# A change to a kernel

A Trainium2 kernel in raw Bass. Each change is traced through the code before it is run; then its result is given, and at the end why.

## The inputs

The reference program's inputs, by name, type and shape:

~~~text
x: float32 [32, 112, 256]
ctx_768: float32 [32, 375, 192]
L0_xattn_Wq: float32 [256, 1024]
L0_xattn_Wkv: float32 [192, 2048]
L0_xattn_Wproj: float32 [1024, 256]
L0_xattn_bproj: float32 [256]
L0_ffn_gate_w: float32 [256, 8]
L0_ffn_gate_up_w: float32 [8, 256, 1024]
L0_ffn_down_w: float32 [8, 512, 256]
~~~

## The kernel

This version passes the check below. Parts that the changes do not touch are left out, as marked.

~~~python
from contextlib import ExitStack
import numpy as np
import concourse.bass as bass
from concourse import mybir
from concourse.alu_op_type import AluOpType as ALU
F32 = mybir.dt.float32
F32R = mybir.dt.float32r
BF16 = mybir.dt.bfloat16
I32 = mybir.dt.int32
U32 = mybir.dt.uint32
ACT = mybir.ActivationFunctionType
AX = mybir.AxisListType
B, LQ, C = 32, 112, 256
LKV, CTX = 375, 192
H, DK = 16, 64
HD = H * DK
P = 128
NP = B // 2
KT, KR = 3, LKV // 3
LKE = LKV + 1
NJ = HD // P
HB = H // 2
# ... lines 23 to 28 stand in the diff
assert CAP == TOK
STRIDE = CAP + P
NT = (2 * TOK + E * (P - 1)) // P
# ... lines 32 to 37 stand in the diff
        out += [("xT", 0), ("xT", 1)]
    if step % 2 == 1:
        out.append(("K", step // 2))
        if odd:
            out.append(("q", step // 2))
    if step in (2, 4, 6):
        out.append(("V", (1, step // 2 - 1)))
    if step in (10, 12, 14):
# ... lines 46 to 56 left out
class Ahead:
    def __init__(self, i):
        self.items = START if i is None else LAST if isinstance(i, int) and i == NP - 1 else PAIR
        k = 0 if i is None else i
        base = 0 if i is None else 1
        self.first = i is None
# ... lines 63 to 84 left out
def known(v):
    return isinstance(v, int)
def there(v, end):
    return not known(v) or 0 <= v < end
def over_pairs(eng, body, first=1, end=NP - 1, tail=True):
# ... lines 90 to 97 left out
def over_tiles(body_of, eng):
    body_of(0)
    with eng.Fori(1, NT // 4) as i:
        body_of(i)
    body_of(NT // 4)
def row_at(t, b):
    return t[:, b, :] if known(b) else t[:, bass.ds(b, 1), :].rearrange("p o k -> p (o k)")
def dram_at(t, b):
# ... lines 106 to 113 stand in the diff
        stack.enter_context(nc.sbuf_tensor("arena", [P, size // 4], F32))
        place = {"at": base + 64}
        def sb(name, shape, dt):
            bytes_ = int(np.prod(shape[1:])) * (2 if dt == BF16 else 4)
            t = nc.alloc_sbuf_tensor_at(name, shape, dt, offset=place["at"])
            place["at"] += (bytes_ + 31) // 32 * 32
            assert place["at"] <= base + size, name
            return t
        def sem(name):
            return stack.enter_context(nc.semaphore(name))
        ident = sb("ident", [P, P], F32)
        before = sb("before", [LQ, LQ], BF16)
        ones = sb("ones", [LQ, P], BF16)
        iota_e = sb("iota_e", [P, E], F32)
        le_mask = sb("le_mask", [P, E, E], F32)
# ... lines 129 to 144 stand in the diff
        WqH = sb("WqH", [P, 2, HD], F32R)
        WqL = sb("WqL", [P, 2, HD], F32R)
        WkvH = sb("WkvH", [P, 2 * HD], F32R)
# ... lines 148 to 157 stand in the diff
        yB = sb("yB", [P, 2, LKE], F32R)
        K_h = sb("K_h", [P, NJ, LKE], F32R)
        K_l = sb("K_l", [P, NJ, LKE], F32R)
        q_h = sb("q_h", [P, NJ, 2 * LQ], F32R)
        q_l = sb("q_l", [P, NJ, 2 * LQ], F32R)
# ... lines 163 to 175 stand in the diff
        stat1 = sb("stat1", [LQ, 2, 6], F32)
        mv1 = sb("mv1", [LQ, 2, 2], F32)
        std1 = sb("std1", [LQ, 2, 2], F32)
# ... lines 179 to 185 stand in the diff
        minus_half = sb("minus_half", [LQ, 2], F32)
        hnT = sb("hnT", [P, 2, LQ], F32)
        neg_top = sb("neg_top", [LQ, 1], F32)
        gates = sb("gates", [LQ, E], F32)
        top = sb("top", [LQ, E], F32)
        top_i = sb("top_i", [LQ, E], U32)
        top_f = sb("top_f", [LQ, 2], F32)
# ... lines 193 to 196 left out
        rank2 = sb("rank2", [LQ, 2], F32)
        bin_row = sb("bin_row", [LQ, 2, 2], I32)
        top_sum = sb("top_sum", [LQ, 1], F32)
        inv_top = sb("inv_top", [LQ, 1], F32)
        part1_end = place["at"]
        wd_at = base + size - E * FJ * C * 4
# ... lines 203 to 219 stand in the diff
        place["at"] = shared_from
        t_cmp = sb("t_cmp", [P, E, CAP // P], F32)
        n_tiles = sb("n_tiles", [P, E], F32)
        t_ee = sb("t_ee", [P, E, E], F32)
        cum = sb("cum", [P, E], F32)
        cum_ex = sb("cum_ex", [P, E], F32)
        t_te = sb("t_te", [P, NT, E], F32)
        t_tc = sb("t_tc", [P, NT, E], F32)
# ... lines 228 to 236 stand in the diff
        down_ps = banks[6:8]
        raw_in = [sem(f"raw_in{k}") for k in range(2)]
        small_in = sem("small_in")
        consts = sem("consts")
        passed = sem("passed")
# ... lines 242 to 251 left out
        pv_made = sem("pv_made")
# ... lines 253 to 257 left out
        st2, ag2, eps2, rs2, hn_done = sem("st2"), sem("ag2"), sem("eps2"), sem("rs2"), sem("hn_done")
        hnT_made, hnT_done = sem("hnT_made"), sem("hnT_done")
        logits_made, top_neg, gates_done = sem("logits_made"), sem("top_neg"), sem("gates_done")
        top_done, topi_done, topf_done = sem("top_done"), sem("topi_done"), sem("topf_done")
        onehot_done, chosen_done = sem("onehot_done"), sem("chosen_done")
# ... lines 263 to 287 stand in the diff
            def load_y(b, slot):
                rows = ctx_in[b:b + 1] if known(b) else ctx_in[bass.ds(b, 1)]
                rows = rows.rearrange("o (k p) c -> p (o k) c", p=KR)
                sp.dma_start(y_sb[:, slot, :, 0:CTX], rows).then_inc(y_in[slot], 16)
                sp.dma_start(y_sb[:, slot, :, CTX:2 * P], rows[:, :, P:CTX]).then_inc(y_in[slot], 16)
            def load_x(pair):
                rows = x[bass.ds(2 * pair, 2)] if not known(pair) else x[2 * pair:2 * pair + 2]
                sp.dma_start(x_sb[:], rows.rearrange("b q c -> q b c")).then_inc(x_in, 16)
            sp.sem_inc(x2_out[1], 16)
# ... lines 297 to 302 left out
            sp.dma_start(gw[:], gate_w.rearrange("(k p) e -> p k e", p=P)).then_inc(small_in, 16)
            sp.dma_start(bias[:], bproj.rearrange("(o c) -> o c", o=1).to_broadcast([LQ, C])).then_inc(small_in, 16)
# ... lines 305 to 311 left out
            sp.wait_ge(xn_done, 2)
# ... lines 313 to 322 stand in the diff
                    sp.wait_ge(w_lo, 4)
                    sp.dma_start(Wgu[:, 0, 1].bitcast(F32),
                                 gate_up_w[0].rearrange("(k p) n -> p k n", p=P)).then_inc(wgu_raw[0], 16)
                    sp.dma_start(Wd[:, early:E].rearrange("p e k n -> p (e k) n"),
                                 down_w[early:E].rearrange("e (k p) n -> p (e k) n", p=P)).then_inc(wd_early, 16)
                for odd in (0, 1):
                    b = 2 * i + odd
                    if there(b, B):
                        if not known(b) or b >= 2:
                            sp.wait_ge(xb_done, b - 1)
                        sp.dma_start(x_res[:, odd, :], dram_at(x, b)).then_inc(xres_in[odd], 16)
# ... lines 334 to 343 left out
            sp.wait_ge(plan, N_PLAN)
            sp.wait_ge(counts_made, B)
            sp.wait_ge(gates_done, B)
            sp.wait_ge(x2_out[0], 16 * NP)
            sp.wait_ge(x2_out[1], 16 * NP + 16)
            sp.wait_ge(scattered[0], 32 * NP)
            sp.wait_ge(scattered[1], 32 * NP)
            sp.wait_ge(pads_out, 16 * E)
            sp.wait_ge(idle_out, 16 * IDLE)
            def load_rows(t, slot):
# ... lines 354 to 392 stand in the diff
            pool.memset(le_mask[:], 1.0).then_inc(consts, 1)
            pool.memset(minus_half[:], -0.5).then_inc(consts, 1)
            pool.memset(running[:], 0.0).then_inc(consts, 1)
            pool.memset(tile_expert[:], 0).then_inc(consts, 1)
            for t in (yA_h, yA_l, yB):
                pool.memset(t[:, :, LKV:LKE].bitcast(F32), 0.0).then_inc(consts, 1)
            pool.iota(iota_e[:], [[1, E]], base=0, channel_multiplier=0,
                      allow_small_or_imprecise_dtypes=True).then_inc(consts, 1)
            pool.iota(iota_tile[:], [[P, CAP // P]], base=0, channel_multiplier=0,
                      allow_small_or_imprecise_dtypes=True).then_inc(consts, 1)
            pool.iota(iota_t[:], [[1, NT]], base=0, channel_multiplier=0,
                      allow_small_or_imprecise_dtypes=True).then_inc(consts, 1)
            pool.iota(iota_p[:], [[STRIDE, E]], base=0, channel_multiplier=1,
                      allow_small_or_imprecise_dtypes=True).then_inc(consts, 1)
# ... lines 407 to 412 stand in the diff
                               pattern=[[1, E], [-1, E]], channel_multiplier=0).then_inc(consts, 1)
            def norm_x(pair):
                pool.wait_ge(ag1, 2 * pair + 2)
                pool.sem_inc(passed, 1)
                pool.tensor_scalar(std1[:, :, 0], mv1[:, :, 1], EPS, None, ALU.add).then_inc(eps1, 1)
# ... lines 418 to 423 left out
                pool.sem_inc(passed, 1)
                for r in range(2):
                    pool.tensor_scalar(xn[:, r, :], x_sb[:, r, :], mv1[:, r, 0:1], std1[:, r, 1:2],
                                       ALU.subtract, ALU.mult).then_inc(xn_done, 1)
# ... lines 428 to 443 stand in the diff
                    if there(b, B):
# ... lines 445 to 448 left out
                            pool.wait_ge(x2_done, b - 1)
# ... lines 450 to 455 stand in the diff
                        pool.tensor_scalar(std2[:, 0:1], mv2[:, 1:2], EPS, None, ALU.add).then_inc(eps2, 1)
                        pool.wait_ge(eps2, b)
                        pool.tensor_tensor(std2[:, 1:2], std2[:, 0:1], minus_half[:, 0:1], ALU.pow).then_inc(rs2, 1)
                        if not known(b) or b >= 3:
# ... lines 460 to 495 stand in the diff
                act.wait_ge(raw_in[slot], 16 * loads)
                nc.scalar.mul(dst, raw[:, slot, :], scale).then_inc(w_hi, 1)
            def evacuate(a, k):
                odd, step, kind, arg = a.items[k]
                src = A_ps[a.bank(k)]
                act.wait_ge(made, a.made(k))
                if kind == "V":
                    half, t = arg
                    nc.scalar.copy(V[:, t, half * 512:half * 512 + 512], src[0:KR, :]).then_inc(v_done, 1)
# ... lines 505 to 526 left out
            def pair(i):
                a = Ahead(i) if there(i, NP) else None
                for odd in (0, 1):
                    b = 2 * i + odd
                    for s in range(H):
# ... lines 532 to 536 left out
                        if there(g, B * H):
# ... lines 538 to 540 left out
                            nc.scalar.activation(prob[:, s % 2, :], S_ps[s % 2][0:LQ, 0:LKV], ACT.Exp,
                                                 bias=neg_max[:, s % 2:s % 2 + 1],
# ... lines 543 to 545 left out
                        if s % 2 == 1 and there(g - 1, B * H):
                            act.wait_ge(probT_made, g)
# ... lines 548 to 553 stand in the diff
                            act.wait_ge(OT_made, n + 1)
                            nc.scalar.copy(OT_h[:, 4 * half:4 * half + 4, :].rearrange("p j q -> p (j q)"),
                                           C_ps[:, 0:4 * LQ]).then_inc(OT_hi, 1)
                        for k in items[1:]:
                            evacuate(a, k)
                        if s == 13 and there(b - 1, B):
# ... lines 560 to 565 stand in the diff
            act.wait_ge(x2_out[0], 16 * NP)
# ... lines 567 to 578 stand in the diff
            hi_of_rows(0, 0)
            def four_tiles(i):
                for k in range(4):
                    t = 4 * i + k
                    if there(t, NT):
                        act.wait_ge(gate_made, t + 1)
                        if not known(t) or t >= 1:
                            act.wait_ge(hid_done, t)
                        nc.scalar.activation(silu[:], gate_ps[k % 2][:], ACT.Silu).then_inc(silu_done, 1)
                    if there(t + 1, NT):
                        hi_of_rows(t + 1, (k + 1) % 2)
                    if there(t - 1, NT):
# ... lines 591 to 597 stand in the diff
            def norm_x(pair):
# ... lines 599 to 601 left out
                for r in range(2):
                    nc.vector.bn_stats(stat1[:, r, :], x_sb[:, r, :]).then_inc(st1, 1)
                for r in range(2):
                    dve.wait_ge(st1, 2 * pair + 1 + r)
                    dve.sem_inc(passed, 1)
                    nc.vector.bn_aggr(mv1[:, r, :], stat1[:, r, :]).then_inc(ag1, 1)
            def low_part(a, k):
                odd, step, kind, arg = a.items[k]
# ... lines 610 to 649 left out
            def normalise(n, k):
                dve.wait_ge(inv_done, n + 1)
                dve.wait_ge(pv_made, HB * n + HB)
                nc.vector.tensor_tensor(O_sb[:, k * 512:k * 512 + 512].rearrange("p (h d) -> p h d", h=HB),
                                        O_ps[0:LQ, :].rearrange("p (h d) -> p h d", h=HB),
                                        inv_sum[:].unsqueeze(2).to_broadcast([LQ, HB, DK]),
                                        ALU.mult).then_inc(O_done, 1)
            def residual(i, b, slot):
# ... lines 658 to 661 left out
                nc.vector.tensor_tensor(x2[:, slot, :], C_ps[0:LQ, 0:C], x_bias[:, slot, :], ALU.add).then_inc(x2_done, 1)
# ... lines 663 to 670 stand in the diff
                nc.vector.max(top[:], gates[:]).then_inc(top_done, 1)
# ... lines 672 to 678 stand in the diff
                dve.wait_ge(topf_done, b + 1)
                nc.vector.tensor_tensor(onehot[:], iota_e[0:LQ, :].unsqueeze(1).to_broadcast([LQ, 2, E]),
                                        top_f[:].unsqueeze(2).to_broadcast([LQ, 2, E]),
                                        ALU.is_equal).then_inc(onehot_done, 1)
                dve.wait_ge(tsum_done, b + 1)
                nc.vector.reciprocal(inv_top[:], top_sum[:]).then_inc(tinv_done, 1)
# ... lines 685 to 691 stand in the diff
                dve.wait_ge(binat_done, b + 1)
                nc.vector.tensor_tensor(running[:], C_ps[:, E:2 * E], running[:], ALU.add).then_inc(running_done, 1)
                nc.vector.tensor_tensor(picked[:], onehot[:], bin_at[:].unsqueeze(1).to_broadcast([LQ, 2, E]),
                                        ALU.mult).then_inc(picked_done, 1)
                dve.wait_ge(picked_done, b + 1)
                nc.vector.tensor_reduce(rank2[:], picked[:], AX.X, ALU.add).then_inc(rank_done, 1)
# ... lines 698 to 705 stand in the diff
                    b = 2 * i + odd
                    for s in range(H):
                        g = H * b + s
# ... lines 709 to 712 left out
                        if there(g, B * H):
                            dve.wait_ge(scores_made, g + 1)
# ... lines 715 to 721 stand in the diff
                            invert_sums(2 * b, 0)
                        if s == 1 and there(b - 2, B):
                            assign(b - 2, odd)
                        items = a.at(odd, s) if a else []
                        for k in items[:1]:
                            low_part(a, k)
                        if s % 2 == 0 and there(g - 1, B * H):
                            dve.wait_ge(probT_made, g)
                            if not known(g) or g >= 3:
                                dve.wait_ge(pv_made, g - 2)
                            nc.vector.tensor_copy(probT[:, 1, :], PT_ps[1][0:KR, 0:KT * LQ]).then_inc(probT_odd, 1)
                        if s in (3, 11) and there(b - (s == 3), B):
                            half = int(s == 3)
                            dve.wait_ge(OT_hi, 2 * (b - half) + half + 1)
                            nc.vector.tensor_tensor(OT_l[:, 4 * half:4 * half + 4, :].rearrange("p j q -> p (j q)"),
# ... lines 737 to 744 stand in the diff
                        if s == 12 and not odd and (not known(i) or i + 1 < NP):
                            norm_x(i + 1)
                        if there(b - 1, B):
                            if s == 13:
                                dve.wait_ge(logits_made, b)
                                nc.vector.tensor_reduce(neg_top[:], C_ps[0:LQ, 0:E], AX.X, ALU.max,
# ... lines 751 to 757 left out
            def step(ins):
                done[0] += 1
# ... lines 760 to 766 stand in the diff
            step(nc.vector.tensor_reduce(n_tiles[:], t_cmp[:], AX.X, ALU.add))
            step(nc.vector.tensor_tensor(t_ee[:], n_tiles[:].unsqueeze(1).to_broadcast([P, E, E]), le_mask[:], ALU.mult))
            step(nc.vector.tensor_reduce(cum[:], t_ee[:], AX.X, ALU.add))
            step(nc.vector.tensor_tensor(cum_ex[:], cum[:], n_tiles[:], ALU.subtract))
            step(nc.vector.tensor_tensor(t_te[:], cum[:].unsqueeze(1).to_broadcast([P, NT, E]),
                                         iota_t[:].unsqueeze(2).to_broadcast([P, NT, E]), ALU.is_le))
            step(nc.vector.tensor_reduce(e_of[:], t_te[:], AX.X, ALU.add))
            step(nc.vector.tensor_tensor(t_tc[:], t_te[:], cum[:].unsqueeze(1).to_broadcast([P, NT, E]), ALU.mult))
            step(nc.vector.tensor_reduce(prev[:], t_tc[:], AX.X, ALU.max))
            step(nc.vector.tensor_tensor(within[:], iota_t[:], prev[:], ALU.subtract))
# ... lines 777 to 796 stand in the diff
                    if there(t - 1, NT):
                        dve.wait_ge(hidT_made, t)
# ... lines 799 to 825 stand in the diff
            def split_product(dst, pairs):
                todo = [(w, m) for wh, wl, mh, ml in pairs for w, m in ((wh, mh), (wh, ml), (wl, mh))]
                for n, (w, m) in enumerate(todo):
                    last = mm(dst, w, m, start=n == 0, stop=n == len(todo) - 1)
                return last
            def make(a, k, pair):
                odd, step, kind, arg = a.items[k]
# ... lines 833 to 842 left out
                if kind == "yT":
                    slot = 0 if step < 0 else odd
                    pe.wait_ge(y_in[slot], 32 * (1 if a.first else pair + 2))
                    for t in range(KT):
                        last = nc.tensor.transpose(dst[:, t * KR:t * KR + KR], y_sb[:, slot, t, arg * P:arg * P + P],
# ... lines 848 to 915 left out
            def weigh(a, i, odd, s, g):
# ... lines 917 to 927 left out
                for t in range(KT):
                    last = mm(O_ps[0:LQ, head % HB * DK:head % HB * DK + DK], probT[:, k, t * LQ:t * LQ + LQ],
                              V[:, t, head * DK:head * DK + DK], start=t == 0, stop=t == KT - 1)
                last.then_inc(pv_made, 1)
            def turn_O(half):
                for j in range(4):
                    last = nc.tensor.transpose(C_ps[:, j * LQ:j * LQ + LQ],
                                               O_sb[:, (4 * half + j) * P:(4 * half + j) * P + P], ident[0:LQ, 0:LQ])
                last.then_inc(OT_made, 1)
            def after_attention(b, s, odd):
# ... lines 938 to 947 left out
                if s == 5 and there(b - 1, B):
# ... lines 949 to 951 left out
                    split_product(C_ps[0:LQ, 0:C], [(OT_h[:, j, :], OT_l[:, j, :], WpH[:, j, :], WpL[:, j, :])
                                                    for j in range(NJ)]).then_inc(proj_made, 1)
                if s == 8 and there(b - 1, B):
# ... lines 955 to 961 stand in the diff
                    pe.wait_ge(O_done, 2 * b + 1)
# ... lines 963 to 965 left out
                if s == 13 and there(b - 1, B):
# ... lines 967 to 971 left out
                    for t in range(2):
                        last = mm(C_ps[0:LQ, 0:E], hnT[:, t, :], gw[:, t, :], start=t == 0, stop=t == 1)
# ... lines 974 to 995 left out
            def turn_rows(i, t, slot):
                pe.wait_ge(h_in_ld[slot], 16 * (i + 1))
                for j in range(2):
                    last = nc.tensor.transpose(hT_ps[:, j * P:j * P + P], h_in[:, slot, j * P:j * P + P], ident[:])
# ... lines 1000 to 1010 left out
            def four_tiles(i):
                experts = experts_from(i, -1, 4) + experts_from(i, 3, 1)
                for k in range(4):
                    t = 4 * i + k
# ... lines 1015 to 1021 stand in the diff
                    if there(t - 1, NT):
                        pe.wait_ge(hid_done, t)
                        if not known(t) or t >= 2:
                            pe.wait_ge(hidT_done, t - 1)
                        for j in range(FJ):
                            last = nc.tensor.transpose(hidT_ps[:, j * P:j * P + P], hid[:, j * P:j * P + P], ident[:])
                        last.then_inc(hidT_made, 1)
                    if there(t + 1, NT):
                        turn_rows(i if k < 3 else i + 1, t + 1, (k + 1) % 4)
                    if there(t, NT):
                        if not known(t) or t >= 2:
                            pe.wait_ge(hid_done, t - 1)
                        hidden(up_ps[k % 2][:], e, k % 2, 1).then_inc(up_made, 1)
                    if there(t - 1, NT):
                        pe.wait_ge(hidT_done, t)
                        if known(t) and t == 1:
                            pe.wait_ge(wd_early, 16)
                            pe.wait_ge(wd_in, 16)
                        if not known(t) or t >= 3:
                            pe.wait_ge(y_done, t - 2)
                        for j in range(FJ):
                            last = mm(down_ps[(k + 1) % 2][:, 0:C], hidT[:, j, :], Wd[:, experts[k], j, :],
                                      start=j == 0, stop=j == FJ - 1)
                        last.then_inc(down_made, 1)
# ... lines 1046 to 1061 left out
~~~

## The check

Each version is built for the chip and then run in the instruction-level simulator with its race detector on. The run must end, and the outputs must be finite and agree with the reference within bounds. A version can fail by a data race, a semaphore race, a deadlock, NaN or inf, wrong values, a read of memory that it has not written, or a refusal by the build. The simulator fills memory that was never written with NaN and refuses most reads of bytes that still belong to an earlier tile. The race detector takes semaphore waits and drains, with what follows from them, as order. Queue order serves between TensorE's matmuls and transposes, except in the row-tile case below; on another engine it does not order a compute instruction's write after an earlier compute instruction's read, whatever the distance. It also counts as data races, when nothing orders them, two engines on one PSUM bank and 32-partition quadrant, reads included; two matmuls from different row tiles of one tiling mode into one bank and quadrant; and two Pool instructions in which different Q7 cores both read or both write the same 16 partitions, the cores being counted from each operand's start partition. A wait on an engine's compute instruction covers its earlier compute instructions. Most reads of SBUF or PSUM bytes last written under another tensor's name are refused, padding included.

## Change 1, to the kernel above

~~~diff
--- before.py
+++ after.py
@@ -23,6 +23,7 @@
 CT = CTX - P
 EPS = 1e-5
 SCALE = DK ** -0.5
+G = 4
 E, FF = 8, 512
 TOK = B * LQ
 CAP = TOK // P * P
@@ -32,6 +33,7 @@
 assert NT % 4 == 3
 IDLE = NT - 2 * TOK // P
 FJ = FF // P
+W = C + 2
 def ahead(odd, step):
     out = []
     if step == 0 and odd:
@@ -106,8 +108,8 @@
     return t[b] if known(b) else t[bass.ds(b, 1)].rearrange("o q c -> (o q) c")
 def attention_and_experts(nc, x, ctx_in, Wq, Wkv, Wproj, bproj, gate_w, gate_up_w, down_w, out):
     x2_dram = nc.dram_tensor("x2_scratch", [B, LQ, C], F32).ap()
-    bins = nc.dram_tensor("bins", [E * STRIDE + IDLE * P, C], F32).ap()
-    y_dram = nc.dram_tensor("expert_rows", [NT * P, C], F32).ap()
+    bins = nc.dram_tensor("bins", [E * STRIDE + IDLE * P, W], F32).ap()
+    y_dram = nc.dram_tensor("expert_rows", [2 * TOK + (E + IDLE) * P, C], F32).ap()
     with ExitStack() as stack:
         base = (nc.sbuf_base + 63) // 64 * 64
         size = (nc.sbuf_usable_end - base) // 64 * 64 - 64
@@ -129,16 +131,13 @@
         iota_tile = sb("iota_tile", [P, CAP // P], F32)
         iota_t = sb("iota_t", [P, NT], F32)
         iota_p = sb("iota_p", [P, E], F32)
-        zero = sb("zero", [P, C], F32)
         running = sb("running", [P, E], F32)
-        choice = sb("choice", [LQ, B, 2], F32)
-        rank = sb("rank", [LQ, B, 2], F32)
-        share = sb("share", [LQ, B, 2], F32)
-        row_of = sb("row_of", [LQ, B, 2], I32)
         tile_row = sb("tile_row", [P, NT], I32)
         tile_expert = sb("tile_expert", [P, NT + 5], I32)
-        row_now = sb("row_now", [LQ, 4, 2], I32)
         pad_row = sb("pad_row", [P, E], I32)
+        dest = sb("dest", [LQ, 2], F32)
+        dest_now = sb("dest_now", [P, 4], I32)
+        share_now = sb("share_now", [P, 4], F32)
         wgu_at = place["at"]
         raw = sb("raw", [P, 2, 2 * 2 * FF], F32)
         shared_from = place["at"]
@@ -148,10 +147,6 @@
         WkvL = sb("WkvL", [P, 2 * HD], F32R)
         WkvT = sb("WkvT", [P, 2 * HD], F32R)
         WkvU = sb("WkvU", [CT, 2 * HD], F32R)
-        WpH = sb("WpH", [P, NJ, C], F32R)
-        WpL = sb("WpL", [P, NJ, C], F32R)
-        gw = sb("gw", [P, 2, E], F32)
-        bias = sb("bias", [LQ, C], F32)
         y_sb = sb("y_sb", [KR, 2, KT, 2 * P], F32)
         yA_h = sb("yA_h", [P, 2, LKE], F32R)
         yA_l = sb("yA_l", [P, 2, LKE], F32R)
@@ -163,13 +158,18 @@
         V = sb("V", [KR, KT, HD], F32)
         prob = sb("prob", [LQ, 2, LKV], F32)
         probT = sb("probT", [KR, 2, KT * LQ], F32)
+        x_sb = sb("x_sb", [LQ, 2, C], F32)
+        assert place["at"] >= shared_from + (E - 1) * 2 * 2 * 2 * FF * 4
+        WpH = sb("WpH", [P, NJ, C], F32R)
+        WpL = sb("WpL", [P, NJ, C], F32R)
+        gw = sb("gw", [P, 2, E], F32)
+        bias = sb("bias", [LQ, C], F32)
         neg_max = sb("neg_max", [LQ, 2], F32)
         row_sum = sb("row_sum", [LQ, 2, HB], F32)
         inv_sum = sb("inv_sum", [LQ, HB], F32)
         O_sb = sb("O_sb", [LQ, HD], F32)
         OT_h = sb("OT_h", [P, NJ, LQ], F32R)
         OT_l = sb("OT_l", [P, NJ, LQ], F32R)
-        x_sb = sb("x_sb", [LQ, 2, C], F32)
         xn = sb("xn", [LQ, 2, C], F32)
         xT_h = sb("xT_h", [P, 2, 2 * LQ], F32R)
         xT_l = sb("xT_l", [P, 2, 2 * LQ], F32R)
@@ -179,7 +179,8 @@
         x_res = sb("x_res", [LQ, 2, C], F32)
         x_bias = sb("x_bias", [LQ, 2, C], F32)
         x2 = sb("x2", [LQ, 2, C], F32)
-        hn = sb("hn", [LQ, 2, C], F32)
+        hn = sb("hn", [LQ, 2, 2, W], F32)
+        pad_rows = sb("pad_rows", [P, E, W], F32)
         stat2 = sb("stat2", [LQ, 6], F32)
         mv2 = sb("mv2", [LQ, 2], F32)
         std2 = sb("std2", [LQ, 2], F32)
@@ -203,17 +204,13 @@
         early = -(-(part1_end - wd_at) // (FJ * C * 4))
         place["at"] = wgu_at
         Wgu = sb("Wgu", [P, E, 2, 2, 2 * FF], F32R)
-        h_in = sb("h_in", [P, 4, C], F32)
+        h_in = sb("h_in", [P, 4, W], F32)
         hT_h = sb("hT_h", [P, 2, 2, P], F32R)
         hT_l = sb("hT_l", [P, 2, 2, P], F32R)
         silu = sb("silu", [P, FF], F32)
         hid = sb("hid", [P, FF], F32)
         hidT = sb("hidT", [P, FJ, P], F32)
         y_out = sb("y_out", [P, 2, C], F32)
-        g_rows = sb("g_rows", [LQ, 4, 2, C], F32)
-        g_x = sb("g_x", [LQ, 4, C], F32)
-        g_sum = sb("g_sum", [LQ, 4, C], F32)
-        g_out = sb("g_out", [LQ, 4, C], F32)
         assert place["at"] <= wd_at
         place["at"] = wd_at
         Wd = sb("Wd", [P, E, FJ, C], F32)
@@ -228,9 +225,11 @@
         e_of = sb("e_of", [P, NT], F32)
         prev = sb("prev", [P, NT], F32)
         within = sb("within", [P, NT], F32)
-        t_be = sb("t_be", [LQ, 2 * B, E], F32)
-        t_bc = sb("t_bc", [LQ, 2 * B, E], F32)
-        first_tile = sb("first_tile", [LQ, 2 * B], F32)
+        place["at"] = shared_from
+        g_rows = sb("g_rows", [LQ, 2, 2, G, C], F32)
+        g_x = sb("g_x", [LQ, 2, G, C], F32)
+        g_sum = sb("g_sum", [LQ, 2, G, C], F32)
+        g_out = sb("g_out", [LQ, 2, G, C], F32)
         banks = [stack.enter_context(nc.psum_tensor(f"bank{k}", [P, 512], F32)) for k in range(8)]
         S_ps, PT_ps, A_ps, O_ps, C_ps = banks[0:2], banks[2:4], banks[4:6], banks[6], banks[7]
         gate_ps, up_ps, hT_ps, hidT_ps = banks[0:2], banks[2:4], banks[4], banks[5]
@@ -263,25 +262,27 @@
         counts_made, binat_done, running_done = sem("counts_made"), sem("binat_done"), sem("running_done")
         picked_done, rank_done, row_done = sem("picked_done"), sem("rank_done"), sem("row_done")
         tsum_done, tinv_done = sem("tsum_done"), sem("tinv_done")
-        kept = sem("kept")
+        hn_twin = sem("hn_twin")
+        kept, next_dest = sem("kept"), sem("next_dest")
         scattered = [sem("scattered0"), sem("scattered1")]
+        pads_ready = sem("pads_ready")
         idle_out, pads_out = sem("idle_out"), sem("pads_out")
         plan = sem("plan")
         wd_early, wd_in = sem("wd_early"), sem("wd_in")
         wgu_raw = [sem(f"wgu_raw{e}") for e in range(E)]
-        wgu_hi, wgu_lo = sem("wgu_hi"), sem("wgu_lo")
+        wgu_hi, wgu_hi0 = sem("wgu_hi"), sem("wgu_hi0")
+        wgu_lo = [sem("wgu_lo_pool"), sem("wgu_lo_dve")]
+        dest_done = sem("dest_done")
         h_in_ld = [sem(f"h_in{k}") for k in range(4)]
         hT_made, hT_hi, hT_lo = sem("hT_made"), sem("hT_hi"), sem("hT_lo")
         gate_made, up_made, silu_done, hid_done = sem("gate_made"), sem("up_made"), sem("silu_done"), sem("hid_done")
         hidT_made, hidT_done, down_made, y_done = sem("hidT_made"), sem("hidT_done"), sem("down_made"), sem("y_done")
         y_store = [sem("y_store0"), sem("y_store1")]
-        g_in = [sem(f"g_in{k}") for k in range(4)]
-        gx_in = [sem(f"gx_in{k}") for k in range(4)]
-        row_ready = sem("row_ready")
+        g_in = [sem(f"g_in{k}") for k in range(2)]
         gsum_done, gout_done = sem("gsum_done"), sem("gout_done")
-        out_store = [sem(f"out_store{k}") for k in range(4)]
-        N_CONSTS = 18
-        N_PLAN = 18
+        out_store = [sem(f"out_store{k}") for k in range(2)]
+        N_CONSTS = 19
+        N_PLAN = 14
         block = stack.enter_context(nc.Block())
         @block.sync
         def _(sp):
@@ -313,10 +314,10 @@
             load_x(1)
             sp.wait_ge(made, a.made([k for k, it in enumerate(START) if it[2:] == ("yT", 1)][1]))
             load_y(3, 1)
-            sp.wait_ge(consts, 1)
+            sp.wait_ge(pads_ready, 1)
             for k in range(IDLE):
                 r = E * STRIDE + k * P
-                sp.dma_start(bins[r:r + P, :], zero[:]).then_inc(idle_out, 16)
+                sp.dma_start(bins[r:r + P, :], pad_rows[:, k, :]).then_inc(idle_out, 16)
             def pair(i):
                 a = Ahead(i)
                 if known(i) and i == NP - 2:
@@ -354,39 +355,39 @@
                 r = sp.value_load(tile_row[0:1, t:t + 1] if known(t) else tile_row[0:1, bass.ds(t, 1)],
                                   min_val=0, max_val=E * STRIDE + (IDLE - 1) * P)
                 sp.dma_start(h_in[:, slot, :], bins[bass.ds(r, P), :]).then_inc(h_in_ld[slot], 16)
-            def load_x2(b, slot):
-                sp.dma_start(g_x[:, slot, :], dram_at(x2_dram, b)).then_inc(gx_in[slot], 16)
             for t in range(3):
                 load_rows(t, t)
-            for b in range(4):
-                load_x2(b, b)
             def four_tiles(i):
                 for k in range(4):
                     t = 4 * i + k
                     if there(t + 3, NT):
                         if not known(t) or t >= 1:
                             sp.wait_ge(hT_made, t)
+                            sp.wait_ge(dest_done, t)
                         load_rows(t + 3, (k + 3) % 4)
-                    if there(t - 1, NT):
-                        sp.wait_ge(y_done, t)
-                        rows = y_dram[(t - 1) * P:t * P, :] if known(t) else y_dram[bass.ds(t * P - P, P), :]
-                        sp.dma_start(rows, y_out[:, (k + 1) % 2, :]).then_inc(y_store[(k + 1) % 2], 16)
             over_tiles(four_tiles, sp)
-            def last_four(i):
-                for k in range(4):
-                    b = 4 * i + k
-                    sp.wait_ge(gout_done, b + 1)
-                    sp.dma_start(dram_at(out, b), g_out[:, k, :]).then_inc(out_store[k], 16)
-                    if not known(i) or i < B // 4 - 1:
-                        load_x2(b + 4, k)
-            with sp.Fori(0, B // 4 - 1) as i:
-                last_four(i)
-            last_four(B // 4 - 1)
-            for k in range(4):
-                sp.wait_ge(out_store[k], 16 * (B // 4))
+            for k in range(2):
+                sp.wait_ge(y_store[k], 16 * ((NT + 1 - k) // 2))
+            def of(t, step):
+                return t[step * G * LQ:step * G * LQ + G * LQ, :].rearrange("(b q) c -> q b c", q=LQ)
+            x2_rows, out_rows = (t.rearrange("b q c -> (b q) c") for t in (x2_dram, out))
+            for n in range(B // G + 1):
+                if n < B // G:
+                    if n >= 2:
+                        sp.wait_ge(gout_done, n - 1)
+                    sp.dma_start(g_x[:, n % 2], of(x2_rows, n)).then_inc(g_in[n % 2], 16)
+                    for k in range(2):
+                        sp.dma_start(g_rows[:, n % 2, k], of(y_dram[k * TOK:k * TOK + TOK, :], n)).then_inc(g_in[n % 2], 16)
+                if n >= 1:
+                    sp.wait_ge(gout_done, n)
+                    sp.dma_start(of(out_rows, n - 1), g_out[:, (n - 1) % 2]).then_inc(out_store[(n - 1) % 2], 16)
+            for k in range(2):
+                sp.wait_ge(out_store[k], 16 * (B // G // 2))
         @block.gpsimd
         def _(pool):
-            pool.memset(zero[:], 0.0).then_inc(consts, 1)
+            pool.memset(pad_rows[:], 0.0).then_inc(consts, 1)
+            pool.iota(dest[:], [[TOK, 2]], base=0, channel_multiplier=1,
+                      allow_small_or_imprecise_dtypes=True).then_inc(consts, 1)
             pool.memset(ident[:], 0.0).then_inc(consts, 1)
             pool.memset(before[:], 1.0).then_inc(consts, 1)
             pool.memset(ones[:], 1.0).then_inc(consts, 1)
@@ -407,6 +408,8 @@
             pool.wait_ge(consts, N_CONSTS - 3)
             pool.affine_select(out=ident[:], in_=ident[:], compare_op=ALU.not_equal, fill=1.0, base=0,
                                pattern=[[-1, P]], channel_multiplier=1).then_inc(consts, 1)
+            pool.iota(pad_rows[:, 0:IDLE, C:C + 1], [[P, IDLE], [1, 1]], base=2 * TOK + E * P, channel_multiplier=1,
+                      allow_small_or_imprecise_dtypes=True).then_inc(pads_ready, 1)
             pool.affine_select(out=before[:], in_=before[:], compare_op=ALU.is_gt, fill=0.0, base=0,
                                pattern=[[1, LQ]], channel_multiplier=-1).then_inc(consts, 1)
             pool.affine_select(out=le_mask[:], in_=le_mask[:], compare_op=ALU.is_ge, fill=0.0, base=0,
@@ -428,16 +431,15 @@
             norm_x(0)
             def scatter(b, slot):
                 pool.wait_ge(row_done, b + 1)
+                pool.wait_ge(hn_twin, b + 1)
+                pool.wait_ge(kept, 2 * b + 2)
                 pool.sem_inc(passed, 1)
                 for k in range(2):
                     pool.indirect_dma_start(bins, bass.IndirectOffsetOnAxis(ap=bin_row[:, slot, k:k + 1], axis=0),
-                                            hn[:, slot, :], None).then_inc(scattered[slot], 16)
-            def split_expert(e):
-                pool.wait_ge(wgu_raw[e], 16)
-                pool.tensor_copy(Wgu[:, e, 0], Wgu[:, e, 1].bitcast(F32)).then_inc(wgu_hi, 1)
-                pool.wait_ge(wgu_hi, e + 1)
+                                            hn[:, slot, k, :], None).then_inc(scattered[slot], 16)
+            def lo_of_expert(e):
                 pool.tensor_tensor(Wgu[:, e, 1], Wgu[:, e, 1].bitcast(F32), Wgu[:, e, 0].bitcast(F32),
-                                   ALU.subtract).then_inc(wgu_lo, 1)
+                                   ALU.subtract).then_inc(wgu_lo[0], 1)
             def pair(i):
                 for odd in (0, 1):
                     b = 2 * i + odd
@@ -450,6 +452,9 @@
                         pool.tensor_tensor(x_bias[:, odd, :], x_res[:, odd, :], bias[:], ALU.add).then_inc(xb_done, 1)
                     if there(b - 2, B):
                         scatter(b - 2, odd)
+                    if known(i) and i == NP and not odd:
+                        pool.wait_ge(wgu_hi, 1)
+                        lo_of_expert(1)
                     if there(b - 1, B):
                         pool.wait_ge(ag2, b)
                         pool.sem_inc(passed, 1)
@@ -460,36 +465,36 @@
                             pool.wait_ge(scattered[1 - odd], 32 * (i - 1 + odd))
                         pool.wait_ge(rs2, b)
                         pool.sem_inc(passed, 1)
-                        pool.tensor_scalar(hn[:, 1 - odd, :], x2[:, 1 - odd, :], mv2[:, 0:1], std2[:, 1:2],
-                                           ALU.subtract, ALU.mult).then_inc(hn_done, 1)
+                        for k, signal in enumerate((hn_done, hn_twin)):
+                            pool.tensor_scalar(hn[:, 1 - odd, k, 0:C], x2[:, 1 - odd, :], mv2[:, 0:1], std2[:, 1:2],
+                                               ALU.subtract, ALU.mult).then_inc(signal, 1)
                     if not odd and (not known(i) or i + 1 < NP):
                         norm_x(i + 1)
                     if known(i) and i == NP - 1 and not odd:
-                        split_expert(0)
+                        pool.wait_ge(wgu_raw[0], 16)
+                        pool.tensor_copy(Wgu[:, 0, 0], Wgu[:, 0, 1].bitcast(F32)).then_inc(wgu_hi0, 1)
+                        pool.wait_ge(wgu_hi0, 1)
+                        lo_of_expert(0)
+                        pool.wait_ge(idle_out, 16 * IDLE)
+                        pool.iota(pad_rows[:, :, C:C + 1], [[P, E], [1, 1]], base=2 * TOK, channel_multiplier=1,
+                                  allow_small_or_imprecise_dtypes=True).then_inc(pads_ready, 1)
             over_pairs(pool, pair, 2)
             pool.wait_ge(plan, 1)
+            pool.wait_ge(pads_ready, 2)
             for e in range(E):
                 pool.indirect_dma_start(bins, bass.IndirectOffsetOnAxis(ap=pad_row[:, e:e + 1], axis=0),
-                                        zero[:], None).then_inc(pads_out, 16)
-            for e in range(1, E):
-                split_expert(e)
-            for k in range(2):
-                pool.wait_ge(y_store[k], 16 * ((NT + 1 - k) // 2))
-            def last_four(i):
-                for s in range(4):
-                    b = 4 * i + s
-                    if not known(i) or i > 0:
-                        pool.wait_ge(g_in[s], 32 * i)
-                        pool.wait_ge(gout_done, b - 3)
-                    pool.tensor_copy(row_now[:, s, :], row_at(row_of, b)).then_inc(row_ready, 1)
-                    pool.wait_ge(row_ready, b + 1)
-                    pool.sem_inc(passed, 1)
-                    for k in range(2):
-                        pool.indirect_dma_start(g_rows[:, s, k, :], None, y_dram,
-                                                bass.IndirectOffsetOnAxis(ap=row_now[:, s, k:k + 1], axis=0)).then_inc(g_in[s], 16)
-            last_four(0)
-            with pool.Fori(1, B // 4) as i:
-                last_four(i)
+                                        pad_rows[:, e, :], None).then_inc(pads_out, 16)
+            def four_tiles(i):
+                for k in range(4):
+                    t = 4 * i + k
+                    if there(t - 1, NT):
+                        pool.wait_ge(y_done, t)
+                        pool.wait_ge(dest_done, t)
+                        pool.sem_inc(passed, 1)
+                        pool.indirect_dma_start(
+                            y_dram, bass.IndirectOffsetOnAxis(ap=dest_now[:, (k + 3) % 4:(k + 3) % 4 + 1], axis=0),
+                            y_out[:, (k + 1) % 2, :], None).then_inc(y_store[(k + 1) % 2], 16)
+            over_tiles(four_tiles, pool)
         @block.scalar
         def _(act):
             def hi_of_weight(dst, slot, loads, scale=1.0):
@@ -548,6 +553,11 @@
                             if not known(g) or g >= 3:
                                 act.wait_ge(pv_made, g - 2)
                             nc.scalar.copy(probT[:, 0, :], PT_ps[0][0:KR, 0:KT * LQ]).then_inc(probT_even, 1)
+                        if known(i) and i == NP and not odd and s == 1:
+                            act.wait_ge(pv_made, B * H)
+                            for e in range(1, E):
+                                act.dma_start(Wgu[:, e, 1].bitcast(F32),
+                                              gate_up_w[e].rearrange("(k p) n -> p k n", p=P)).then_inc(wgu_raw[e], 16)
                         if s in (3, 11) and there(b - (s == 3), B):
                             half = s == 3
                             n = 2 * (b - half) + half
@@ -560,6 +570,10 @@
                             act.wait_ge(top_neg, b)
                             nc.scalar.activation(gates[:], C_ps[0:LQ, 0:E], ACT.Exp,
                                                  bias=neg_top[:, 0:1]).then_inc(gates_done, 1)
+                        if known(i) and i == NP and not odd and s in (3, 13):
+                            for e in (1, 2, 3, 4) if s == 3 else (5, 6, 7):
+                                act.wait_ge(wgu_raw[e], 16)
+                                nc.scalar.copy(Wgu[:, e, 0], Wgu[:, e, 1].bitcast(F32)).then_inc(wgu_hi, 1)
             over_pairs(act, pair)
             act.wait_ge(plan, N_PLAN)
             act.wait_ge(counts_made, B)
@@ -567,12 +581,9 @@
             act.wait_ge(x2_out[1], 16 * NP + 16)
             act.wait_ge(scattered[0], 32 * NP)
             act.wait_ge(scattered[1], 32 * NP)
-            act.wait_ge(h_in_ld[2], 16)
+            act.wait_ge(pads_out, 16 * E)
             act.dma_start(Wd[:, 0:early].rearrange("p e k n -> p (e k) n"),
                           down_w[0:early].rearrange("e (k p) n -> p (e k) n", p=P)).then_inc(wd_in, 16)
-            for e in range(1, E):
-                act.dma_start(Wgu[:, e, 1].bitcast(F32),
-                              gate_up_w[e].rearrange("(k p) n -> p k n", p=P)).then_inc(wgu_raw[e], 16)
             def hi_of_rows(t, slot):
                 act.wait_ge(hT_made, t + 1)
                 nc.scalar.copy(hT_h[:, slot].rearrange("p k n -> p (k n)"), hT_ps[:, 0:2 * P]).then_inc(hT_hi, 1)
@@ -591,7 +602,9 @@
                         act.wait_ge(down_made, t)
                         if not known(t) or t >= 3:
                             act.wait_ge(y_store[(k + 1) % 2], 16 * (2 * i + (k - 1) // 2))
-                        nc.scalar.copy(y_out[:, (k + 1) % 2, :], down_ps[(k + 1) % 2][:, 0:C]).then_inc(y_done, 1)
+                        act.wait_ge(dest_done, t)
+                        nc.scalar.mul(y_out[:, (k + 1) % 2, :], down_ps[(k + 1) % 2][:, 0:C],
+                                      share_now[:, (k + 3) % 4:(k + 3) % 4 + 1]).then_inc(y_done, 1)
             over_tiles(four_tiles, act)
         @block.vector
         def _(dve):
@@ -663,8 +676,15 @@
                 dve.wait_ge(x2_done, b + 1)
                 nc.vector.bn_stats(stat2[:], x2[:, slot, :]).then_inc(st2, 1)
                 dve.wait_ge(st2, b + 1)
+                if not known(b) or b >= 1:
+                    dve.wait_ge(hn_twin, b)
                 dve.sem_inc(passed, 1)
                 nc.vector.bn_aggr(mv2[:], stat2[:]).then_inc(ag2, 1)
+            def lo_of_experts(first, end):
+                for e in range(first, end):
+                    dve.wait_ge(wgu_hi, e)
+                    nc.vector.tensor_tensor(Wgu[:, e, 1], Wgu[:, e, 1].bitcast(F32), Wgu[:, e, 0].bitcast(F32),
+                                            ALU.subtract).then_inc(wgu_lo[1], 1)
             def choose(b):
                 dve.wait_ge(gates_done, b + 1)
                 dve.sem_inc(passed, 1)
@@ -672,7 +692,7 @@
                 dve.wait_ge(top_done, b + 1)
                 dve.sem_inc(passed, 1)
                 nc.vector.max_index(top_i[:], top[:], gates[:]).then_inc(topi_done, 1)
-            def mark(b):
+            def mark(b, slot):
                 dve.wait_ge(topi_done, b + 1)
                 nc.vector.tensor_copy(top_f[:], top_i[:, 0:2]).then_inc(topf_done, 1)
                 nc.vector.tensor_reduce(top_sum[:], top[:, 0:2], AX.X, ALU.add).then_inc(tsum_done, 1)
@@ -685,7 +705,10 @@
                 dve.wait_ge(onehot_done, b + 1)
                 nc.vector.tensor_tensor(chosen[:], onehot[:, 0, :], onehot[:, 1, :], ALU.add).then_inc(chosen_done, 1)
                 dve.wait_ge(tinv_done, b + 1)
-                nc.vector.tensor_scalar(row_at(share, b), top[:, 0:2], inv_top[:, 0:1], None, ALU.mult).then_inc(kept, 1)
+                nc.vector.tensor_scalar(hn[:, slot, :, C + 1], top[:, 0:2], inv_top[:, 0:1], None, ALU.mult).then_inc(kept, 1)
+                dve.wait_ge(next_dest, b)
+                nc.vector.tensor_copy(hn[:, slot, :, C], dest[:]).then_inc(kept, 1)
+                nc.vector.tensor_scalar(dest[:], dest[:], float(LQ), None, ALU.add).then_inc(next_dest, 1)
             def assign(b, slot):
                 dve.wait_ge(counts_made, b + 1)
                 nc.vector.tensor_tensor(bin_at[:], C_ps[0:LQ, 0:E], running[0:LQ, :], ALU.add).then_inc(binat_done, 1)
@@ -698,8 +721,6 @@
                 dve.wait_ge(rank_done, b + 1)
                 nc.vector.scalar_tensor_tensor(bin_row[:, slot, :], top_f[:], float(STRIDE), rank2[:],
                                                ALU.mult, ALU.add).then_inc(row_done, 1)
-                nc.vector.tensor_copy(row_at(rank, b), rank2[:]).then_inc(kept, 1)
-                nc.vector.tensor_copy(row_at(choice, b), top_f[:]).then_inc(kept, 1)
             def pair(i):
                 a = Ahead(i) if there(i, NP) else None
                 for odd in (0, 1):
@@ -715,7 +736,7 @@
                             nc.vector.tensor_reduce(neg_max[:, s % 2:s % 2 + 1], S_ps[s % 2][0:LQ, 0:LKV],
                                                     AX.X, ALU.max, negate=True).then_inc(max_done, 1)
                         if s == 15 and there(b - 1, B):
-                            mark(b - 1)
+                            mark(b - 1, 1 - odd)
                         if s == 1 and there(b - 1, B):
                             invert_sums(2 * b - 1, 1)
                         if s == 9 and there(b, B):
@@ -737,8 +758,12 @@
                                                     C_ps[:, 0:4 * LQ],
                                                     OT_h[:, 4 * half:4 * half + 4, :].rearrange("p j q -> p (j q)").bitcast(F32),
                                                     ALU.subtract).then_inc(OT_lo, 1)
+                        if known(i) and i == NP and not odd and s == 3:
+                            lo_of_experts(2, 4)
                         if s == 5 and there(b - 1, B):
                             residual(i, b - 1, 1 - odd)
+                            if known(b) and b == B:
+                                lo_of_experts(4, 5)
                         if s == 8 and there(b - 1, B):
                             dve.wait_ge(hnT_made, b)
                             nc.vector.tensor_copy(hnT[:].rearrange("p k q -> p (k q)"), C_ps[:, 0:2 * LQ]).then_inc(hnT_done, 1)
@@ -760,7 +785,6 @@
                 ins.then_inc(plan, 1)
                 dve.wait_ge(plan, done[0])
             dve.wait_ge(running_done, B)
-            dve.wait_ge(kept, 3 * B)
             step(nc.vector.tensor_tensor(pad_row[:], iota_p[:], running[:], ALU.add))
             step(nc.vector.tensor_tensor(t_cmp[:], running[:].unsqueeze(2).to_broadcast([P, E, CAP // P]),
                                          iota_tile[:].unsqueeze(1).to_broadcast([P, E, CAP // P]), ALU.is_gt))
@@ -777,20 +801,20 @@
             step(nc.vector.tensor_scalar(within[:], within[:], float(P), None, ALU.mult))
             step(nc.vector.scalar_tensor_tensor(tile_row[:], e_of[:], float(STRIDE), within[:], ALU.mult, ALU.add))
             step(nc.vector.tensor_scalar(tile_expert[:, 1:NT + 1], e_of[:], float(E - 1), None, ALU.min))
-            choices = choice[:].rearrange("p b k -> p (b k)")
-            step(nc.vector.tensor_tensor(t_be[:], choices.unsqueeze(2).to_broadcast([LQ, 2 * B, E]),
-                                         iota_e[0:LQ, :].unsqueeze(1).to_broadcast([LQ, 2 * B, E]), ALU.is_equal))
-            step(nc.vector.tensor_tensor(t_bc[:], t_be[:], cum_ex[0:LQ, :].unsqueeze(1).to_broadcast([LQ, 2 * B, E]), ALU.mult))
-            step(nc.vector.tensor_reduce(first_tile[:], t_bc[:], AX.X, ALU.add))
-            step(nc.vector.scalar_tensor_tensor(row_of[:].rearrange("p b k -> p (b k)"), first_tile[:], float(P),
-                                                rank[:].rearrange("p b k -> p (b k)"), ALU.mult, ALU.add))
             assert done[0] == N_PLAN
+            lo_of_experts(5, E)
             def lo_of_rows(t, slot):
                 dve.wait_ge(hT_hi, t + 1)
                 nc.vector.tensor_tensor(hT_l[:, slot].rearrange("p k n -> p (k n)"), hT_ps[:, 0:2 * P],
                                         hT_h[:, slot].rearrange("p k n -> p (k n)").bitcast(F32),
                                         ALU.subtract).then_inc(hT_lo, 1)
+            def keep_dest(t, i, slot):
+                if not known(t) or t >= 4:
+                    dve.wait_ge(y_store[slot % 2], 16 * i)
+                nc.vector.tensor_copy(dest_now[:, slot:slot + 1], h_in[:, slot, C:C + 1])
+                nc.vector.tensor_copy(share_now[:, slot:slot + 1], h_in[:, slot, C + 1:C + 2]).then_inc(dest_done, 1)
             lo_of_rows(0, 0)
+            keep_dest(0, 0, 0)
             def four_tiles(i):
                 for k in range(4):
                     t = 4 * i + k
@@ -799,27 +823,20 @@
                         nc.vector.tensor_copy(hidT[:].rearrange("p j n -> p (j n)"), hidT_ps[:]).then_inc(hidT_done, 1)
                     if there(t + 1, NT):
                         lo_of_rows(t + 1, (k + 1) % 2)
+                        keep_dest(t + 1, 2 * i + (k - 3) // 2 + 1, (k + 1) % 4)
                     if there(t, NT):
                         dve.wait_ge(silu_done, t + 1)
                         dve.wait_ge(up_made, t + 1)
                         nc.vector.tensor_tensor(hid[:], up_ps[k % 2][:], silu[:], ALU.mult).then_inc(hid_done, 1)
             over_tiles(four_tiles, dve)
-            def last_four(i):
-                for s in range(4):
-                    b = 4 * i + s
-                    dve.wait_ge(gx_in[s], 16 * (i + 1))
-                    dve.wait_ge(g_in[s], 32 * (i + 1))
-                    w = row_at(share, b)
-                    nc.vector.scalar_tensor_tensor(g_sum[:, s, :], g_rows[:, s, 0, :], w[:, 0:1], g_x[:, s, :],
-                                                   ALU.mult, ALU.add).then_inc(gsum_done, 1)
-                    dve.wait_ge(gsum_done, b + 1)
-                    if not known(i) or i > 0:
-                        dve.wait_ge(out_store[s], 16 * i)
-                    nc.vector.scalar_tensor_tensor(g_out[:, s, :], g_rows[:, s, 1, :], w[:, 1:2], g_sum[:, s, :],
-                                                   ALU.mult, ALU.add).then_inc(gout_done, 1)
-            last_four(0)
-            with dve.Fori(1, B // 4) as i:
-                last_four(i)
+            for n in range(B // G):
+                k = n % 2
+                dve.wait_ge(g_in[k], 48 * (n // 2 + 1))
+                nc.vector.tensor_tensor(g_sum[:, k], g_x[:, k], g_rows[:, k, 0], ALU.add).then_inc(gsum_done, 1)
+                dve.wait_ge(gsum_done, n + 1)
+                if n >= 2:
+                    dve.wait_ge(out_store[k], 16 * (n // 2))
+                nc.vector.tensor_tensor(g_out[:, k], g_sum[:, k], g_rows[:, k, 1], ALU.add).then_inc(gout_done, 1)
         @block.tensor
         def _(pe):
             mm = nc.tensor.matmul
@@ -955,7 +972,7 @@
                     pe.wait_ge(x2_done, b)
                     pe.wait_ge(hn_done, b)
                     for t in range(2):
-                        last = nc.tensor.transpose(C_ps[:, t * LQ:t * LQ + LQ], hn[:, 1 - odd, t * P:t * P + P],
+                        last = nc.tensor.transpose(C_ps[:, t * LQ:t * LQ + LQ], hn[:, 1 - odd, 0, t * P:t * P + P],
                                                    ident[0:LQ, 0:LQ])
                     last.then_inc(hnT_made, 1)
                 if s == 11 and there(b, B):
@@ -1015,7 +1032,9 @@
                     if there(t, NT):
                         e = experts[k + 1]
                         pe.wait_ge(hT_lo, t + 1)
-                        pe.wait_ge(wgu_lo, e + 1)
+                        if known(t) and t == 0:
+                            pe.wait_ge(wgu_lo[0], 2)
+                            pe.wait_ge(wgu_lo[1], E - 2)
                         if not known(t) or t >= 2:
                             pe.wait_ge(silu_done, t - 1)
                         hidden(gate_ps[k % 2][:], e, k % 2, 0).then_inc(gate_made, 1)
~~~

### Trace

1. Hunks in order.
- Constants G = 4, W = C + 2 = 258.
- `bins` widens to W columns; `y_dram` grows to 2·TOK + (E + IDLE)·P rows.
- `zero`, `choice`, `rank`, `share`, `row_of`, `row_now` go; `dest`, `dest_now`, `share_now` arrive.
- `WpH`, `WpL`, `gw`, `bias`, `x_sb` move around an assert.
- `hn` becomes [LQ, 2, 2, W]; `pad_rows` is new.
- `h_in` becomes W wide; `g_*` move to `shared_from`; `t_be`, `t_bc`, `first_tile` go.
- New semaphores are `hn_twin`, `next_dest`, `pads_ready`, `wgu_hi0`, two `wgu_lo`, `dest_done`; N_CONSTS = 19, N_PLAN = 14.
- SP: idle rows from `pad_rows`, loads wait on `dest_done`, a final loop over four-batch groups.
- Pool: iotas, twin `hn` writes, low parts of experts 0 and 1, a scatter of `y_out`.
- ACT: early `Wgu` loads, high parts, scaled `y_out`.
- DVE: `lo_of_experts`, `mark` with `dest`, `keep_dest`, the final sums.
- PE: the `hn` index and the `wgu_lo` waits.

2. Shapes. TOK = 32·112 = 3584 = CAP, STRIDE = 3712, NT = 8184 // 128 = 63, IDLE = 7. `y_dram` has 7168 + 15·128 = 9088 rows. The largest idle destination is 7168 + 1024 + 6·128 + 127 = 9087, which is inside.

3. Does N_CONSTS = 19 match? Before the selects stand `pad_rows`, `dest`, `ident`, `before`, `ones`, `le_mask`, `minus_half`, `running`, `tile_expert`, three `yA/yB` memsets and four iotas: 16. Three selects follow, making 19. `pool.wait_ge(consts, N_CONSTS - 3)` therefore covers the `pad_rows` memset before its iota. The second iota waits on `idle_out, 16 * IDLE`, so the idle stores have finished reading column C.

4. `scatter(b, slot)` reads `hn[:, slot, k, :]`. Columns 0:C come from the two Pool instructions and columns C and C+1 from `mark`. It waits on `hn_twin, b + 1` and `kept, 2 * b + 2`; `mark` gives two `kept` increments a batch. Slot reuse: at b = 3 Pool waits for `scattered[0]` ≥ 32 before rewriting. DVE's column writes follow through `hn_done`, PE's transpose and `hnT_made`. Both are covered.

5. `mv2[:, 0:1]` is now read by two Pool instructions. `dve.wait_ge(hn_twin, b)` before `bn_aggr` covers the second of them. For `std2[:, 1:2]`, the wait on `eps2` covers the twin, which was issued earlier on Pool.

6. The new code in `mark`, for b = 0:
`dve.wait_ge(next_dest, b)` passes at 0;
`tensor_copy(hn[:, slot, :, C], dest[:]).then_inc(kept, 1)` reads `dest`;
`tensor_scalar(dest[:], dest[:], float(LQ), None, ALU.add).then_inc(next_dest, 1)` writes `dest`.
Is the write ordered after the copy's read? No wait stands between the two lines. The `next_dest` wait comes before the copy and orders only the previous batch's add ahead of it. `kept` is waited on by Pool, not by DVE here. Both instructions are on VectorE, where the detector does not accept queue order for a write after an earlier read. The Trainium skill's page on VectorE also states that the flush between ops is no data-visibility fence, though what it measures is a read after a write.

7. Could another edge close it? The next DVE wait comes after the add. The neighbouring code shows what an ordering edge looks like: `bin_at` reads `running`, then `dve.wait_ge(binat_done, b + 1)`, then `running` is written. The `dest` pair has no counterpart. At b = 1 and b = 31 the pair is the same, so the unordered access is present on every trip, from `mark(0)` in batch 1, s = 15.

8. `keep_dest`: for tile 4 (i = 0, k = 3) the count is 0 + 0 + 1 = 1, which is tile 0's store. For tile 6 (i = 1, k = 1) it is 2, covering tiles 0 and 2. For tile 7 (k = 2) it is 2, covering tiles 1 and 3. ACT waits for the store of tile u − 2 before writing `y_out`, so stores sharing a semaphore do not overlap. The first copy has no increment, but `dest_done` on the next DVE instruction covers it. `load_rows(t + 3)` waits on `dest_done, t`, releasing slot (t − 1) % 4. These counts hold.

9. `lo_of_experts` covers 2–3, 4, 5–7: six increments, matching `E - 2`. Pool gives two for experts 0 and 1. Each subtraction waits on its own `wgu_hi` count.

10. `Wgu` overlaps the planning scratch. An expert takes 2·2·1024·4 = 16384 bytes and `raw` takes 16384, so `Wgu[:, 1]` begins at `shared_from`. `place["at"] = shared_from` also places `t_cmp`, `t_ee`, `t_te` there. ACT now writes `Wgu[:, 1, 0]` at s = 3 of the last pair, before the plan steps. Does the plan overwrite it? The scratch is about 6 KB (896 + 32 + 256 + 32 + 32 + 2016 + 2016 + 3·256) and lies within the 8192-byte high half of expert 1. DVE runs it after `hnT_made`, hence after Pool's `lo_of_expert(1)`, so ordered but destructive. Nothing reloads that half. PE's later read of expert 1 would meet bytes last written under other names. This is a second fault, met much later.

11. Final sums: `g_in[k]` gets 48 per group. A reload at n ≥ 2 waits on `gout_done, n - 1`. `g_sum[k]` is rewritten at n = 2 after the wait on `gsum_done, 2`, whose instruction was issued after group 0's last read. That closes.

12. Ranking. The write to `dest` straight after the copy that reads it is unordered on every schedule and is met in the first batch. The overwritten high half of expert 1 would be met only in the expert phase. The forecast is a data race on `dest`.

Verdict before the run: it fails with a data race (chance of passing: 3 in 100).

### Result

The version read memory that it had not written, or went out of bounds.

~~~text
RuntimeError: Attempt to read data for sbuf tensor Wgu_122 (id: 80) accessed memory that's potentially conflicting with
  - t_cmp_131 (line 120, 
~~~

## Trying a fix

Step 10 found this: t_cmp is the first scratch tensor at `shared_from`, where Wgu's expert 1 begins. The message is cut after t_cmp. Scratch needs bytes dead by planning but outside Wgu, such as WpH's. Step 6's printed gap on `dest` is mended too.

~~~diff
--- before.py
+++ after.py
@@ -161,4 +161,5 @@
         x_sb = sb("x_sb", [LQ, 2, C], F32)
         assert place["at"] >= shared_from + (E - 1) * 2 * 2 * 2 * FF * 4
+        plan_at = place["at"]
         WpH = sb("WpH", [P, NJ, C], F32R)
         WpL = sb("WpL", [P, NJ, C], F32R)
@@ -215,5 +216,5 @@
         place["at"] = wd_at
         Wd = sb("Wd", [P, E, FJ, C], F32)
-        place["at"] = shared_from
+        place["at"] = plan_at
         t_cmp = sb("t_cmp", [P, E, CAP // P], F32)
         n_tiles = sb("n_tiles", [P, E], F32)
@@ -709,4 +710,5 @@
                 dve.wait_ge(next_dest, b)
                 nc.vector.tensor_copy(hn[:, slot, :, C], dest[:]).then_inc(kept, 1)
+                dve.wait_ge(kept, 2 * b + 2)
                 nc.vector.tensor_scalar(dest[:], dest[:], float(LQ), None, ALU.add).then_inc(next_dest, 1)
             def assign(b, slot):
~~~

The scratch takes 6048 bytes, inside WpH's 8192 and past Wgu's end by the assert. PE's last use of WpH is the projection of batch 31, whose result DVE reads before planning; h_in and its neighbours are written only after the plan. The `kept` wait counts both increments of the batch, so it cannot block. The risk is a left-out ordering or a later fault that this one hid. Chance of passing: 85 in 100.

The patched version passed the check.

The pass bears out the move away from expert 1; the patched version was not run on a chip. The patch cures the overlap by moving the scratch onto `WpH`'s bytes, and the early loads stay. The tie from PE's projection to the plan steps rests partly on left-out waits. The extra `kept` wait was not tested alone.

## Why change 1 failed

The deciding rule is the check's: most reads of SBUF or PSUM bytes last written under another tensor's name are refused.

Before the change the scratch had the same placement, but ACT loaded experts 1 to 7 only after `act.wait_ge(plan, N_PLAN)`, so the scratch was dead by then. A chip would be harmed too, since the code puts planning numbers over weights in use (not run).

The trace in hindsight. Step 10 found the real cause, with the right bytes and order, and then called it "a second fault, met much later". Step 12 is what failed: it forecast a data race on `dest` from steps 6 and 7. That no wait stands between the copy and the in-place add is true.

The failing run reported the `Wgu` read instead, although the `dest` pair comes up from the first batch on. The stated detector rule points the other way, and the printed text does not show whether the detector accepts the pair or whether the run stopped before a race was reported. The patched version puts a wait between the two lines, so its pass does not show whether the check needs that wait, and nothing is settled about `dest` on a chip.

Step 12 ranked this reading of a checker rule above an overwrite fixed by plain arithmetic. The code settled the overwrite before the run. The counts in steps 2, 3, 8 and 9 recount correctly, but step 9 is loose on one name: the subtraction of expert 0 waits on `wgu_hi0`, not on `wgu_hi`.

To carry over. When loads or conversions are moved ahead of a wait, list every tensor placed at the same offsets and check that it is either done with before the moved write or first written after the last read of the moved data. Here the scratch at `shared_from` was safe while the `Wgu` loads, and with them the conversion of expert 1, stood behind `plan`.
